# A change to a kernel

A Trainium2 kernel in Tile for eight cores. Each change is traced through the code before it is run; then its result is given, and at the end why.

## The inputs

From the reference program:

~~~python
kernel_name = 'mk_sandwich_d1_jaxref_r8_2d8a92'
~~~

The reference program's inputs, by name, type and shape, before any split over the cores:

~~~text
L0_attn_x: bfloat16 [2, 1024, 128]
L0_attn_w_in: bfloat16 [384, 128]
L0_attn_kernel_offsets: bfloat16 [16, 16]
L0_attn_kernel_amplitudes: bfloat16 [16, 16]
L0_attn_kernel_sharpness: bfloat16 [16, 16]
L0_ffn_ln1_w: bfloat16 [128]
L0_ffn_ln1_b: bfloat16 [128]
L0_ffn_w_qkv: bfloat16 [128, 384]
L0_ffn_w_proj: bfloat16 [128, 128]
L0_ffn_ln2_w: bfloat16 [128]
L0_ffn_ln2_b: bfloat16 [128]
L0_ffn_gate_w: bfloat16 [128, 8]
L0_ffn_gate_b: bfloat16 [8]
L0_ffn_w1: bfloat16 [8, 128, 512]
L0_ffn_w2: bfloat16 [8, 512, 128]
~~~

## The kernel

This version passes the check below. Lines that stand in the diff are not repeated here, as marked.

~~~python
# ... lines 1 to 14 stand in the diff
NREL = 1152
WLEN = 136
# ... lines 17 to 102 stand in the diff
            mv = sm.tile([128, 2], F32, name="mv", tag="mv")
            nc.vector.bn_aggr(out=mv[:], in_=st[:])
# ... lines 105 to 233 stand in the diff
            nc.vector.tensor_tensor(out=x1[:], in0=x1[:], in1=xq[b][:], op=ALU.add)
            mv1, r1 = ln_stats(x1[:], "b")
            u = const.tile([128, 128], F32, name=f"u_{b}")
            nc.vector.tensor_scalar(out=u[:], in0=x1[:], scalar1=mv1[:, 0:1], scalar2=r1[:], op0=ALU.subtract, op1=ALU.mult)
            mv2, r2 = ln_stats(u[:], "c")
            xh = wk.tile([128, 128], BF, name="xh")
# ... lines 240 to 341 stand in the diff
            nc.vector.tensor_tensor(out=ob[:], in0=x3[:], in1=x1s[b][:], op=ALU.add)
# ... lines 343 to 348 stand in the diff
~~~

## The check

Each version is built for the chip and then run in the instruction-level simulator with its race detector on. The run must end, and the outputs must be finite and agree with the reference within bounds. A version can fail by a data race, a semaphore race, a deadlock, NaN or inf, wrong values, a read of memory that it has not written, or a refusal by the build. The simulator fills memory that was never written with NaN and refuses most reads of bytes that still belong to an earlier tile. Tile gives a tile its slot at its first write; tiles of one tag take their slots in the order in which the code first writes them, while other ready work may be reordered; a deadlock over slots is found when the kernel is built. The race detector takes semaphore waits and drains, with what follows from them, as order. Queue order serves between TensorE's matmuls and transposes, except in the row-tile case below; on another engine it does not order a compute instruction's write after an earlier compute instruction's read, whatever the distance. It also counts as data races, when nothing orders them, two engines on one PSUM bank and 32-partition quadrant, reads included; two matmuls from different row tiles of one tiling mode into one bank and quadrant; and two Pool instructions in which different Q7 cores both read or both write the same 16 partitions, the cores being counted from each operand's start partition. A wait on an engine's compute instruction covers its earlier compute instructions. Most reads of SBUF or PSUM bytes last written under another tensor's name are refused, padding included.

## Change 1, to the kernel above

~~~diff
--- before.py
+++ after.py
@@ -1,14 +1,14 @@
 import numpy as np
+import ml_dtypes
 import concourse.bass as bass
 from concourse import mybir
+from contextlib import ExitStack
 F32 = mybir.dt.float32
 BF = mybir.dt.bfloat16
-I32 = mybir.dt.int32
 U32 = mybir.dt.uint32
 ACT = mybir.ActivationFunctionType
 ALU = mybir.AluOpType
-AX = mybir.AxisListType
-H, HD, D, L, B = 16, 8, 128, 1024, 2
+H, L, B = 16, 1024, 2
 EPS = 1e-5
 SC = 1.0 / np.sqrt(8.0)
 NE, HID = 8, 512
@@ -17,86 +17,97 @@
 GROUPS = [list(range(8))]
 def input_shard_spec():
     return {}
-def _const_table():
-    t = np.zeros((128, 128 + 128 + 4 + 32 + 8), np.float32)
+def _bf_table():
+    t = np.zeros((128, 128 + 128 + 16), np.float32)
     p = np.arange(128)
     t[:, 0:128] = np.eye(128)
     t[:, 128:256] = np.eye(128)[::-1]
-    t[p, 256 + (p % 32) // 8] = 1.0
-    t[p, 260 + p // 16] = 1.0
-    t[p, 260 + 16 + 8 + p // 16] = 1.0
-    t[:, 292:300] = np.arange(8)[None, :]
+    t[p, 256 + p // 8] = 1.0
+    return t.astype(ml_dtypes.bfloat16)
+def _f32_table():
+    t = np.zeros((128, 128 + 8 + 8), np.float32)
+    p = np.arange(128)
+    t[:, 0:128] = np.eye(128)
+    t[p, 128 + p // 16] = 1.0
+    t[:, 136:144] = np.arange(8)[None, :]
     return t
 def kernel(tc, ins, outs):
     nc = tc.nc
     ins = {k: v[tuple(slice(None) for _ in v.shape)] for k, v in ins.items()}
     x = ins["L0_attn_x"]
     out = outs[0]
-    from contextlib import ExitStack
     with ExitStack() as es:
         const = es.enter_context(tc.tile_pool(name="const", bufs=1))
-        sm = es.enter_context(tc.tile_pool(name="sm", bufs=2))
+        sm = es.enter_context(tc.tile_pool(name="sm", bufs=3))
         wk = es.enter_context(tc.tile_pool(name="wk", bufs=2))
-        pp = es.enter_context(tc.tile_pool(name="pp", bufs=6))
+        pp = es.enter_context(tc.tile_pool(name="pp", bufs=16))
         dr = es.enter_context(tc.tile_pool(name="dr", bufs=1, space=bass.MemoryType.DRAM))
         psS = es.enter_context(tc.tile_pool(name="psS", bufs=2, space=bass.MemoryType.PSUM))
-        psO = es.enter_context(tc.tile_pool(name="psO", bufs=1, space=bass.MemoryType.PSUM))
-        psM = es.enter_context(tc.tile_pool(name="psM", bufs=1, space=bass.MemoryType.PSUM))
+        psO = es.enter_context(tc.tile_pool(name="psO", bufs=2, space=bass.MemoryType.PSUM))
+        psM = es.enter_context(tc.tile_pool(name="psM", bufs=2, space=bass.MemoryType.PSUM))
         pid_sp = nc.sync.partition_id()
         pid_pool = nc.gpsimd.partition_id()
-        xa, xq = [], []
-        for b in range(B):
-            t = const.tile([128, 8, 128], BF, name=f"xa{b}")
-            xa.append(t)
-            t = const.tile([128, 128], BF, name=f"xq{b}")
-            xq.append(t)
-        ctab_f = const.tile([128, 300], F32, name="ctab_f")
-        ctab = const.tile([128, 300], BF, name="ctab")
+        xa0 = const.tile([128, 8, 128], BF, name="xa0")
+        xq = [const.tile([128, 128], BF, name=f"xq{b}") for b in range(B)]
+        xk1 = const.tile([128, 128], BF, name="xk1")
+        ctab = const.tile([128, 272], BF, name="ctab")
+        ftab = const.tile([128, 144], F32, name="ftab")
         win = const.tile([128, 3, 128], BF, name="win")
-        off = const.tile([128, 2], BF, name="off")
-        shp = const.tile([128, 2], BF, name="shp")
-        amp = const.tile([128, 2], BF, name="amp")
+        kp3 = const.tile([128, 3, 2], BF, name="kp3")
         wqkv = const.tile([128, 384], BF, name="wqkv")
         wproj = const.tile([128, 128], BF, name="wproj")
         gw = const.tile([128, 8], BF, name="gw")
         w1 = const.tile([128, NE, HID], BF, name="w1")
         w2 = const.tile([128, 4, NE, 128], BF, name="w2")
         ln1 = const.tile([128, 2], BF, name="ln1")
+        ln2 = const.tile([128, 2], BF, name="ln2")
         ln2w = const.tile([128, 128], BF, name="ln2w")
         ln2b = const.tile([128, 128], BF, name="ln2b")
         gb = const.tile([128, 8], BF, name="gb")
-        tabd = nc.inline_tensor(_const_table(), name="ctabd")
-        nc.sync.dma_start(out=xa[0][:], in_=x[0].rearrange("(p k) d -> p k d", k=8))
-        nc.scalar.dma_start(out=ctab_f[:], in_=tabd[:, :])
-        nc.scalar.dma_start(out=win[:], in_=ins["L0_attn_w_in"].rearrange("(t e) d -> e t d", e=128))
+        btab = nc.inline_tensor(_bf_table(), name="btabd")
+        ftabd = nc.inline_tensor(_f32_table(), name="ftabd")
+        nc.sync.dma_start(out=xa0[:], in_=x[0].rearrange("(p k) d -> p k d", k=8))
         with nc.allow_non_contiguous_dma(reason="tiny"):
-            for t, n in ((off, "offsets"), (shp, "sharpness"), (amp, "amplitudes")):
-                nc.gpsimd.dma_start(out=t[:], in_=ins[f"L0_attn_kernel_{n}"].flatten().rearrange("(g p) -> p g", p=128))
-        for b in range(B):
-            nc.sync.dma_start(out=xq[b][:], in_=x[b, bass.ds(pid_sp * 128, 128), :])
-        nc.scalar.dma_start(out=xa[1][:], in_=x[1].rearrange("(p k) d -> p k d", k=8))
-        nc.sync.dma_start(out=wqkv[:], in_=ins["L0_ffn_w_qkv"][:, :])
+            for i, n in enumerate(("offsets", "sharpness", "amplitudes")):
+                nc.scalar.dma_start(out=kp3[:, i, :], in_=ins[f"L0_attn_kernel_{n}"].flatten().rearrange("(g p) -> p g", p=128))
+        nc.sync.dma_start(out=xq[0][:], in_=x[0, bass.ds(pid_sp * 128, 128), :])
+        nc.scalar.dma_start(out=ctab[:], in_=btab[:, :])
+        nc.sync.dma_start(out=win[:], in_=ins["L0_attn_w_in"].rearrange("(t e) d -> e t d", e=128))
+        nc.sync.dma_start(out=ftab[:], in_=ftabd[:, :])
+        nc.sync.dma_start(out=xq[1][:], in_=x[1, bass.ds(pid_sp * 128, 128), :])
+        nc.sync.dma_start(out=xk1[:], in_=x[1].rearrange("(p k) d -> p k d", k=8)[:, bass.ds(pid_sp, 1), :].rearrange("p o d -> p (o d)"))
+        nc.sync.dma_start(out=wqkv[:], in_=ins["L0_ffn_w_qkv"])
         with nc.allow_non_contiguous_dma(reason="tiny"):
             nc.sync.dma_start(out=ln1[:, 0:1], in_=ins["L0_ffn_ln1_w"].unsqueeze(1))
             nc.sync.dma_start(out=ln1[:, 1:2], in_=ins["L0_ffn_ln1_b"].unsqueeze(1))
-        nc.sync.dma_start(out=wproj[:], in_=ins["L0_ffn_w_proj"][:, :])
-        nc.sync.dma_start(out=gw[:], in_=ins["L0_ffn_gate_w"][:, :])
+            nc.sync.dma_start(out=ln2[:, 0:1], in_=ins["L0_ffn_ln2_w"].unsqueeze(1))
+            nc.sync.dma_start(out=ln2[:, 1:2], in_=ins["L0_ffn_ln2_b"].unsqueeze(1))
+        nc.sync.dma_start(out=wproj[:], in_=ins["L0_ffn_w_proj"])
+        nc.sync.dma_start(out=gw[:], in_=ins["L0_ffn_gate_w"])
         nc.sync.dma_start(out=ln2w[:], in_=ins["L0_ffn_ln2_w"].unsqueeze(0).to_broadcast([128, 128]))
         nc.sync.dma_start(out=ln2b[:], in_=ins["L0_ffn_ln2_b"].unsqueeze(0).to_broadcast([128, 128]))
         nc.sync.dma_start(out=gb[:], in_=ins["L0_ffn_gate_b"].unsqueeze(0).to_broadcast([128, 8]))
-        nc.sync.dma_start(out=w1[:], in_=ins["L0_ffn_w1"].rearrange("e d h -> d e h"))
-        for e in range(NE):
-            nc.sync.dma_start(out=w2[:, :, e, :], in_=ins["L0_ffn_w2"][e].rearrange("(c p) d -> p c d", p=128))
-        nc.vector.tensor_copy(ctab[:], ctab_f[:])
+        def load_moe():
+            nc.sync.dma_start(out=w1[:], in_=ins["L0_ffn_w1"].rearrange("e d h -> d e h"))
+            for e in range(NE):
+                nc.sync.dma_start(out=w2[:, :, e, :], in_=ins["L0_ffn_w2"][e].rearrange("(c p) d -> p c d", p=128))
         ident = ctab[:, 0:128]
         rev = ctab[:, 128:256]
-        qmask = ctab_f[:, 256:260]
-        identf = ctab_f[:, 0:128]
-        iota8 = ctab_f[:, 292:300]
+        mask16 = ctab[:, 256:272]
+        identf = ftab[:, 0:128]
+        iota8 = ftab[:, 136:144]
         nhalf = const.tile([128, 8], F32, name="nhalf")
         nc.gpsimd.memset(nhalf[:], -0.5)
-        def rsqrt(o, v, n):
-            nc.gpsimd.tensor_tensor(out=o, in0=v, in1=nhalf[:, 0:n], op=ALU.pow)
+        nfi = const.tile([128, NREL], F32, name="nfi")
+        nc.gpsimd.iota(nfi[:], pattern=[[1, NREL]], base=0, channel_multiplier=0, allow_small_or_imprecise_dtypes=True)
+        base8 = const.tile([128, 8], F32, name="base8")
+        nc.gpsimd.iota(base8[:], pattern=[[128, 8]], base=-1023, channel_multiplier=0, allow_small_or_imprecise_dtypes=True)
+        mybase = const.tile([128, 1], F32, name="mybase")
+        nc.gpsimd.tensor_copy(mybase[:], base8[:, bass.ds(pid_pool, 1)])
+        qmask = const.tile([128, 8, 128, 2], BF, name="qmask")
+        for i in range(4):
+            nc.gpsimd.tensor_copy(
+                qmask[:, 2 * i:2 * i + 2], mask16[:, 4 * i:4 * i + 4].rearrange("p (a b) -> p a b", b=2).unsqueeze(2).to_broadcast([128, 2, 128, 2]))
         def ln_stats(src, tag):
             st = sm.tile([128, 6], F32, name="st", tag="st")
             nc.vector.bn_stats(out=st[:], in_=src)
@@ -105,129 +116,142 @@
             ve = sm.tile([128, 1], F32, name="ve", tag="ve")
             nc.vector.tensor_scalar_add(ve[:], mv[:, 1:2], EPS)
             r = sm.tile([128, 1], F32, name="r", tag="r" + tag)
-            rsqrt(r[:], ve[:], 1)
+            nc.gpsimd.tensor_tensor(out=r[:], in0=ve[:], in1=nhalf[:, 0:1], op=ALU.pow)
             return mv, r
-        nfi = const.tile([128, NREL], F32, name="nfi")
-        nc.gpsimd.iota(nfi[:], pattern=[[1, NREL]], base=0, channel_multiplier=0, allow_small_or_imprecise_dtypes=True)
-        base8 = const.tile([128, 8], F32, name="base8")
-        nc.gpsimd.iota(base8[:], pattern=[[128, 8]], base=-1023, channel_multiplier=0, allow_small_or_imprecise_dtypes=True)
-        mybase = const.tile([128, 1], F32, name="mybase")
-        nc.gpsimd.tensor_copy(mybase[:], base8[:, bass.ds(pid_pool, 1)])
         nb = const.tile([128, 2], F32, name="nb")
-        nc.vector.tensor_scalar(out=nb[:], in0=off[:], scalar1=-1.0, scalar2=mybase[:], op0=ALU.mult, op1=ALU.add)
         nsh = const.tile([128, 2], F32, name="nsh")
-        nc.vector.scalar_tensor_tensor(out=nsh[:], in0=shp[:], scalar=-1.0, in1=shp[:], op0=ALU.mult, op1=ALU.min)
         ampf = const.tile([128, 2], F32, name="ampf")
-        nc.vector.tensor_copy(ampf[:], amp[:])
-        A = const.tile([128, 2, 16], BF, name="A")
+        nc.vector.scalar_tensor_tensor(out=nsh[:], in0=kp3[:, 1, :], scalar=-1.0, in1=kp3[:, 1, :], op0=ALU.mult, op1=ALU.min)
+        nc.vector.tensor_copy(ampf[:], kp3[:, 2, :])
+        nc.vector.tensor_scalar(out=nb[:], in0=kp3[:, 0, :], scalar1=-1.0, scalar2=mybase[:], op0=ALU.mult, op1=ALU.add)
+        A = const.tile([128, 2, 8], BF, name="A")
         G = const.tile([128, 2, NREL], BF, name="G")
         for g in range(2):
-            nc.vector.tensor_scalar(out=A[:, g, :], in0=ctab_f[:, 260 + 16 * g:276 + 16 * g], scalar1=ampf[:, g:g + 1], scalar2=None, op0=ALU.mult)
+            nc.vector.tensor_scalar(out=A[:, g, :], in0=ftab[:, 128:136], scalar1=ampf[:, g:g + 1], scalar2=None, op0=ALU.mult)
+        for g in range(2):
             sq = wk.tile([128, NREL], F32, name="sq")
             nc.scalar.activation(sq[:], nfi[:], ACT.Square, bias=nb[:, g:g + 1])
             nc.scalar.activation(G[:, g, :], sq[:], ACT.Exp, scale=nsh[:, g:g + 1])
-        E16 = const.tile([16, NREL], BF, name="E16")
-        for c in range(3):
-            bp = psM.tile([16, 384], F32, name="bp", tag="m0")
+        W = const.tile([128, 8, WLEN, 2], BF, name="W")
+        def bias_tail():
+            bp = psM.tile([128, 9, 16], F32, name="bp", tag="m")
+            Gv = G[:].rearrange("p g (n c) -> p g n c", c=9)
             for g in range(2):
-                nc.tensor.matmul(bp[:], A[:, g, :], G[:, g, c * 384:(c + 1) * 384], start=(g == 0), stop=(g == 1))
-            nc.scalar.activation(E16[:, c * 384:(c + 1) * 384], bp[:], ACT.Exp)
-        Ed = dr.tile([16, NREL], BF, name="Ed")
-        nc.sync.dma_start(out=Ed[:], in_=E16[:])
-        W = []
-        for par in range(2):
-            w = const.tile([128, H, WLEN], BF, name=f"W{par}")
-            src = Ed[:, :]
-            ap = bass.AP(tensor=src.tensor, offset=src.offset + par, ap=[[8, 128], [NREL, 16], [1, WLEN if par == 0 else WLEN - 1]])
-            nc.sync.dma_start(out=w[:, :, 0:(WLEN if par == 0 else WLEN - 1)], in_=ap)
-            W.append(w)
+                for c in range(9):
+                    nc.tensor.matmul(bp[:, c, 8 * g:8 * g + 8], Gv[:, g, :, c], A[:, g, :], start=True, stop=True)
+            E = const.tile([128, 8, 9, 2], BF, name="E")
+            nc.scalar.activation(E[:].rearrange("p a c b -> p c a b"), bp[:].rearrange("p c (a b) -> p c a b", b=2), ACT.Exp)
+            Ed = dr.tile([8, NREL, 2], BF, name="Ed")
+            with nc.allow_non_contiguous_dma(reason="36 byte rows"):
+                nc.sync.dma_start(out=Ed[:].rearrange("a (p c) b -> p a (c b)", c=9), in_=E[:].rearrange("p a c b -> p a (c b)"))
+            src = Ed[:]
+            ap = bass.AP(tensor=src.tensor, offset=src.offset, ap=[[16, 128], [2 * NREL, 8], [1, 2 * WLEN]])
+            nc.sync.dma_start(out=W[:].rearrange("p a m b -> p a (m b)"), in_=ap)
         wT = const.tile([128, 3, 128], BF, name="wT")
-        tp = psM.tile([128, 3, 128], BF, name="tp", tag="m0")
+        tp = psM.tile([128, 3, 128], BF, name="tp", tag="m")
         for i in range(3):
             nc.tensor.transpose(tp[:, i, :], win[:, i, :], ident)
         nc.vector.tensor_copy(wT[:], tp[:])
         def make_qbd(qT_ps, tag):
-            q = const.tile([128, 4, 128], BF, name="qbd" + tag)
-            nc.vector.tensor_tensor(
-                out=q[:],
-                in0=qT_ps.unsqueeze(1).to_broadcast([128, 4, 128]),
-                in1=qmask.unsqueeze(2).to_broadcast([128, 4, 128]),
-                op=ALU.mult,
-            )
+            q2 = wk.tile([128, 128, 2], BF, name="q2")
+            nc.vector.tensor_copy(q2[:], qT_ps.unsqueeze(2).to_broadcast([128, 128, 2]))
+            q = const.tile([128, 8, 256], BF, name="qbd" + tag)
+            for i in range(4):
+                nc.vector.tensor_tensor(
+                    out=q[:, 2 * i:2 * i + 2, :],
+                    in0=q2[:].rearrange("p q b -> p (q b)").unsqueeze(1).to_broadcast([128, 2, 256]),
+                    in1=qmask[:, 2 * i:2 * i + 2].rearrange("p a q b -> p a (q b)"),
+                    op=ALU.mult,
+                )
             return q
-        def attention(kt_of, v_of, qbd, bias, tag):
+        def attention(kt_of, v_of, qbd, bias, res):
             o = psO.tile([128, H, 9], F32, name="o", tag="o")
             for kt in range(8):
                 ktile = kt_of(kt)
                 vt = v_of(kt)
                 for half in range(2):
-                    s = psS.tile([128, 8, 128], F32, name="s", tag="s")
+                    s = psS.tile([128, 4, 256], F32, name="s", tag="s")
                     for gg in range(2):
-                        g = 2 * half + gg
-                        nc.tensor.matmul(
-                            s[:, 4 * gg:4 * gg + 4, :], ktile[32 * g:32 * g + 32, :], qbd[32 * g:32 * g + 32, :, :],
-                            start=True, stop=True,
-                        )
-                    p = pp.tile([128, 8, 128], BF, name="p", tag="p")
-                    nc.scalar.activation(p[:], s[:], ACT.Exp, scale=float(SC))
+                        a = 4 * half + 2 * gg
+                        nc.tensor.matmul(s[:, 2 * gg:2 * gg + 2, :], ktile, qbd[:, a:a + 2, :], start=True, stop=True)
+                    p = pp.tile([128, 4, 128, 2], BF, name="p", tag="p")
+                    nc.scalar.activation(p[:].rearrange("p a q b -> p a (q b)"), s[:], ACT.Exp, scale=float(SC))
                     if bias:
                         sh = 7 - kt
-                        wv = W[sh % 2][:, 8 * half:8 * half + 8, (sh - sh % 2):(sh - sh % 2) + 128]
-                        nc.vector.tensor_tensor(out=p[:], in0=p[:], in1=wv, op=ALU.mult)
+                        nc.vector.tensor_tensor(out=p[:], in0=p[:], in1=W[:, 4 * half:4 * half + 4, sh:sh + 128, :], op=ALU.mult)
                     for hh in range(8):
                         h = 8 * half + hh
                         nc.tensor.matmul(
-                            o[:, h, :], p[:, hh, :], vt[:, h, :],
+                            o[:, h, :], p[:, hh // 2, :, hh % 2], vt[:, h, :],
                             start=(kt == 0 and h == 0), stop=(kt == 7 and h == 15), skip_group_check=True,
                         )
+                    yield
             li = sm.tile([128, H], F32, name="li")
             nc.vector.reciprocal(li[:], o[:, :, 8])
-            att = wk.tile([128, 128], F32, name="att")
+            att = wk.tile([128, 128], F32 if bias else BF, name="att")
             nc.vector.tensor_tensor(
                 out=att[:].rearrange("p (h d) -> p h d", d=8), in0=o[:, :, 0:8],
                 in1=li[:].unsqueeze(2).to_broadcast([128, H, 8]), op=ALU.mult,
             )
-            return att
-        def prep1(b):
-            st = wk.tile([128, 9, 6], F32, name="pst")
-            mv = wk.tile([128, 9, 2], F32, name="pmv")
-            for k in range(9):
-                src = xa[b][:, k, :] if k < 8 else xq[b][:]
-                nc.vector.bn_stats(out=st[:, k, :], in_=src)
+            res.append(att)
+        def prep_xT(srcs, mats, pool_apply):
+            n = len(srcs)
+            st = wk.tile([128, 3, 6], F32, name="pst")
+            mv = wk.tile([128, 3, 2], F32, name="pmv")
+            for k in range(n):
+                nc.vector.bn_stats(out=st[:, k, :], in_=srcs[k])
+            for k in range(n):
                 nc.vector.bn_aggr(out=mv[:, k, :], in_=st[:, k, :])
-            rs = wk.tile([128, 9], F32, name="prs")
-            ve = wk.tile([128, 9], F32, name="pve")
-            nc.vector.tensor_scalar_add(ve[:], mv[:, :, 1], EPS)
-            nc.gpsimd.tensor_tensor(out=rs[:, 0:8], in0=ve[:, 0:8], in1=nhalf[:], op=ALU.pow)
-            nc.gpsimd.tensor_tensor(out=rs[:, 8:9], in0=ve[:, 8:9], in1=nhalf[:, 0:1], op=ALU.pow)
-            xT = wk.tile([128, 9, 128], BF, name="xT")
-            for grp in ((0, 1, 2, 3, 4, 5, 6, 7), (8,)):
-                tpx = psM.tile([128, len(grp), 128], BF, name="tpx", tag="m0")
-                for n, k in enumerate(grp):
-                    xn = wk.tile([128, 128], BF, name="xn")
-                    src = xa[b][:, k, :] if k < 8 else xq[b][:]
-                    nc.vector.tensor_scalar(out=xn[:], in0=src, scalar1=mv[:, k, 0:1], scalar2=rs[:, k:k + 1], op0=ALU.subtract, op1=ALU.mult)
-                    nc.tensor.transpose(tpx[:, n, :], xn[:], rev if k < 8 else ident)
-                nc.vector.tensor_copy(xT[:, grp[0]:grp[-1] + 1, :], tpx[:])
-            KT = const.tile([128, 8, 128], BF, name=f"KT{b}")
-            Vx = const.tile([128, 8, H, 9], BF, name=f"Vx{b}")
-            nc.gpsimd.memset(Vx[:, :, :, 8:9], 1.0)
-            qp = psM.tile([128, 128], F32, name="qp", tag="m0")
-            nc.tensor.matmul(qp[:], wT[:, 2, :], xT[:, 8, :], start=True, stop=True)
-            qbd = make_qbd(qp[:], f"1{b}")
-            for c in range(2):
-                kp = psM.tile([128, 4, 128], F32, name="kp", tag="m1")
-                nc.tensor.matmul(kp[:], wT[:, 0, :], xT[:, 4 * c:4 * c + 4, :], start=True, stop=True)
-                nc.vector.tensor_copy(KT[:, 4 * c:4 * c + 4, :], kp[:])
-                vp = psM.tile([128, 4, 128], F32, name="vp", tag="m2")
-                for j in range(4):
-                    nc.tensor.matmul(vp[:, j, :], xT[:, 4 * c + j, :], wT[:, 1, :], start=True, stop=True)
-                nc.vector.tensor_copy(Vx[:, 4 * c:4 * c + 4, :, 0:8], vp[:].rearrange("p k (h d) -> p k h d", d=8))
-            return KT, Vx, qbd
-        x1s, us, pays, evs, qb2 = [], [], [], [], []
-        for b in range(B):
-            KT, Vx, qbd = prep1(b)
-            att = attention(lambda kt: KT[:, kt, :], lambda kt: Vx[:, kt, :, :], qbd, True, f"a{b}")
+            rs = wk.tile([128, 3], F32, name="prs")
+            ve = wk.tile([128, 3], F32, name="pve")
+            nc.vector.tensor_scalar_add(ve[:, 0:n], mv[:, 0:n, 1], EPS)
+            nc.gpsimd.tensor_tensor(out=rs[:, 0:n], in0=ve[:, 0:n], in1=nhalf[:, 0:n], op=ALU.pow)
+            tpx = psM.tile([128, 3, 128], BF, name="tpx", tag="m")
+            xT = wk.tile([128, 3, 128], BF, name="xT", bufs=3)
+            for k in range(n):
+                xn = wk.tile([128, 128], BF, name="xn", bufs=3)
+                eng = nc.gpsimd if pool_apply else nc.vector
+                eng.tensor_scalar(out=xn[:], in0=srcs[k], scalar1=mv[:, k, 0:1], scalar2=rs[:, k:k + 1], op0=ALU.subtract, op1=ALU.mult)
+                nc.tensor.transpose(tpx[:, k, :], xn[:], mats[k])
+            nc.vector.tensor_copy(xT[:, 0:n, :], tpx[:, 0:n, :])
+            return xT
+        KT0 = const.tile([128, 8, 128], BF, name="KT0")
+        Vx0 = const.tile([128, 8, H, 9], BF, name="Vx0")
+        nc.gpsimd.memset(Vx0[:, :, :, 8:9], 1.0)
+        pay = []
+        for i in range(3):
+            t = const.tile([128, 272], BF, name=f"pay{i}")
+            nc.gpsimd.memset(t[:, 128:272].rearrange("p (h d) -> p h d", d=9)[:, :, 8:9], 1.0)
+            pay.append(t)
+        ev = [const.tile([128, 8, 272], BF, name=f"ev{i}") for i in range(3)]
+        def kv0(xT, i0, kts):
+            n = len(kts)
+            kv = psM.tile([128, 4, 128], F32, name="kv", tag="m")
+            nc.tensor.matmul(kv[:, 0:n, :], wT[:, 0, :], xT[:, i0:i0 + n, :], start=True, stop=True)
+            for j in range(n):
+                nc.tensor.matmul(kv[:, 2 + j, :], xT[:, i0 + j, :], wT[:, 1, :], start=True, stop=True)
+            nc.vector.tensor_copy(KT0[:, kts[0]:kts[0] + n, :], kv[:, 0:n, :])
+            nc.vector.tensor_copy(Vx0[:, kts[0]:kts[0] + n, :, 0:8], kv[:, 2:2 + n, :].rearrange("p k (h d) -> p k h d", d=8))
+        def kvq_pay(i, kT_lhs, kT_rhs, v_lhs, v_rhs, q_lhs, q_rhs, tag):
+            kv = psM.tile([128, 3, 128], F32, name="kvq", tag="m")
+            nc.tensor.matmul(kv[:, 0, :], kT_lhs, kT_rhs, start=True, stop=True)
+            nc.tensor.matmul(kv[:, 1, :], v_lhs, v_rhs, start=True, stop=True)
+            nc.tensor.matmul(kv[:, 2, :], q_lhs, q_rhs, start=True, stop=True)
+            nc.vector.tensor_copy(pay[i][:, 0:128], kv[:, 0, :])
+            nc.vector.tensor_copy(pay[i][:, 128:272].rearrange("p (h d) -> p h d", d=9)[:, :, 0:8], kv[:, 1, :].rearrange("p (h d) -> p h d", d=8))
+            with tc.collective(replica_groups=GROUPS, shared_outs=[ev[i][:]], sems=1) as cc:
+                (recv,) = cc.sems
+                inc = cc.remote_dma_broadcast_einops(ev[i][:], pay[i][:], remote_sem=recv, repeat="R p f -> S p R f")
+                cc.wait_inc(recv, inc, acquire=[ev[i][:]])
+            return make_qbd(kv[:, 2, :], tag)
+        def ev_attention(i, qbd, bias, res):
+            return attention(
+                lambda kt: ev[i][:, kt, 0:128],
+                lambda kt: ev[i][:, kt, 128:272].rearrange("p (h d) -> p h d", d=9),
+                qbd, bias, res)
+        x1s, us, qb2 = [], [], []
+        ln1f = const.tile([128, 2], F32, name="ln1f")
+        def post1(b, att):
             mv, r = ln_stats(att[:], "a")
             x1 = const.tile([128, 128], F32, name=f"x1_{b}")
             nc.vector.tensor_scalar(out=x1[:], in0=att[:], scalar1=mv[:, 0:1], scalar2=r[:], op0=ALU.subtract, op1=ALU.mult)
@@ -240,102 +264,114 @@
             nc.vector.tensor_scalar(out=xh[:], in0=u[:], scalar1=mv2[:, 0:1], scalar2=r2[:], op0=ALU.subtract, op1=ALU.mult)
             x1s.append(x1)
             us.append(u)
-            tpu = psM.tile([128, 128], BF, name="tpu", tag="m0")
+            tpu = psM.tile([128, 128], BF, name="tpu", tag="m")
             nc.tensor.transpose(tpu[:], xh[:], ident)
-            ln1f = const.tile([128, 2], F32, name=f"ln1f{b}")
-            nc.vector.tensor_copy(ln1f[:], ln1[:])
             xnT = wk.tile([128, 128], BF, name="xnT")
             nc.vector.tensor_scalar(out=xnT[:], in0=tpu[:], scalar1=ln1f[:, 0:1], scalar2=ln1f[:, 1:2], op0=ALU.mult, op1=ALU.add)
-            pay = const.tile([128, 272], BF, name=f"pay{b}")
-            nc.gpsimd.memset(pay[:, 128:272].rearrange("p (h d) -> p h d", d=9)[:, :, 8:9], 1.0)
-            kp = psM.tile([128, 128], F32, name="kp2", tag="m1")
-            nc.tensor.matmul(kp[:], wqkv[:, 128:256], xnT[:], start=True, stop=True)
-            nc.vector.tensor_copy(pay[:, 0:128], kp[:])
-            vp = psM.tile([128, 128], F32, name="vp2", tag="m2")
-            nc.tensor.matmul(vp[:], xnT[:], wqkv[:, 256:384], start=True, stop=True)
-            nc.vector.tensor_copy(pay[:, 128:272].rearrange("p (h d) -> p h d", d=9)[:, :, 0:8], vp[:].rearrange("p (h d) -> p h d", d=8))
-            qp = psM.tile([128, 128], F32, name="qp2", tag="m0")
-            nc.tensor.matmul(qp[:], wqkv[:, 0:128], xnT[:], start=True, stop=True)
-            qb2.append(make_qbd(qp[:], f"2{b}"))
-            ev = const.tile([128, 8, 272], BF, name=f"ev{b}")
-            with tc.collective(replica_groups=GROUPS, shared_outs=[ev[:]], sems=1) as cc:
-                (recv,) = cc.sems
-                inc = cc.remote_dma_broadcast_einops(ev[:], pay[:], remote_sem=recv, repeat="R p f -> S p R f")
-                cc.wait_inc(recv, inc, acquire=[ev[:]])
-            evs.append(ev)
-        for b in range(B):
-            ev = evs[b]
-            att = attention(
-                lambda kt: ev[:, kt, 0:128],
-                lambda kt: ev[:, kt, 128:272].rearrange("p (h d) -> p h d", d=9),
-                qb2[b], False, f"m{b}")
-            attb = wk.tile([128, 128], BF, name="attb")
-            nc.vector.tensor_copy(attb[:], att[:])
-            tpy = psM.tile([128, 128], BF, name="tpy", tag="m0")
-            nc.tensor.transpose(tpy[:], attb[:], ident)
+            qb2.append(kvq_pay(1 + b, wqkv[:, 128:256], xnT[:], xnT[:], wqkv[:, 256:384], wqkv[:, 0:128], xnT[:], f"2{b}"))
+        gwc = const.tile([128, 8], F32, name="gwc")
+        gbias = const.tile([128, 8], F32, name="gbias")
+        def gate_consts():
+            ln2f = const.tile([128, 2], F32, name="ln2f")
+            nc.vector.tensor_copy(ln2f[:], ln2[:])
+            gws = wk.tile([128, 8], F32, name="gws")
+            nc.vector.tensor_scalar(out=gws[:], in0=gw[:], scalar1=ln2f[:, 0:1], scalar2=None, op0=ALU.mult)
+            mean1 = const.tile([128, 128], F32, name="mean1")
+            nc.gpsimd.memset(mean1[:], 1.0 / 128)
+            bcol = wk.tile([128, 128], F32, name="bcol")
+            nc.vector.tensor_copy(bcol[:], ln2f[:, 1:2].to_broadcast([128, 128]))
+            gwf = wk.tile([128, 8], F32, name="gwf")
+            nc.vector.tensor_copy(gwf[:], gw[:])
+            cp = psM.tile([128, 2, 8], F32, name="cp", tag="m")
+            nc.tensor.matmul(cp[:, 0, :], mean1[:], gws[:], start=True, stop=True)
+            nc.tensor.matmul(cp[:, 1, :], bcol[:], gwf[:], start=True, stop=True)
+            nc.vector.tensor_tensor(out=gwc[:], in0=gws[:], in1=cp[:, 0, :], op=ALU.subtract)
+            nc.vector.tensor_tensor(out=gbias[:], in0=gb[:], in1=cp[:, 1, :], op=ALU.add)
+        def tail(b, att, last):
+            tpy = psM.tile([128, 128], BF, name="tpy", tag="m")
+            nc.tensor.transpose(tpy[:], att[:], ident)
             yT = wk.tile([128, 128], BF, name="yT")
             nc.vector.tensor_copy(yT[:], tpy[:])
-            pj = psM.tile([128, 128], F32, name="pj", tag="m1")
+            yield
+            pj = psM.tile([128, 128], F32, name="pj", tag="m")
             nc.tensor.matmul(pj[:], yT[:], wproj[:], start=True, stop=True)
             x2 = wk.tile([128, 128], F32, name="x2")
             nc.vector.tensor_tensor(out=x2[:], in0=pj[:], in1=us[b][:], op=ALU.add)
+            tpf = psM.tile([128, 128], F32, name="tpf", tag="m")
+            nc.tensor.transpose(tpf[:], x2[:], identf)
             mv, r = ln_stats(x2[:], "d")
-            xf = wk.tile([128, 128], F32, name="xf")
-            nc.vector.tensor_scalar(out=xf[:], in0=x2[:], scalar1=mv[:, 0:1], scalar2=r[:], op0=ALU.subtract, op1=ALU.mult)
-            nc.vector.tensor_tensor(out=xf[:], in0=xf[:], in1=ln2w[:], op=ALU.mult)
-            nc.vector.tensor_tensor(out=xf[:], in0=xf[:], in1=ln2b[:], op=ALU.add)
-            xfb = wk.tile([128, 128], BF, name="xfb")
-            nc.vector.tensor_copy(xfb[:], xf[:])
-            tpf = psM.tile([128, 128], F32, name="tpf", tag="m0")
-            nc.tensor.transpose(tpf[:], xf[:], identf)
             xfT = wk.tile([128, 128], F32, name="xfT")
             nc.vector.tensor_copy(xfT[:], tpf[:])
-            gwf = const.tile([128, 8], F32, name=f"gwf{b}")
-            nc.vector.tensor_copy(gwf[:], gw[:])
-            lg = psM.tile([128, 8], F32, name="lg", tag="m1")
-            nc.tensor.matmul(lg[:], xfT[:], gwf[:], start=True, stop=True)
+            lg = psM.tile([128, 8], F32, name="lg", tag="m")
+            nc.tensor.matmul(lg[:], xfT[:], gwc[:], start=True, stop=True)
+            yield
+            xf = wk.tile([128, 128], F32, name="xf")
             lgs = wk.tile([128, 8], F32, name="lgs")
-            nc.vector.tensor_tensor(out=lgs[:], in0=lg[:], in1=gb[:], op=ALU.add)
+            nc.vector.scalar_tensor_tensor(out=lgs[:], in0=lg[:], scalar=r[:], in1=gbias[:], op0=ALU.mult, op1=ALU.add)
             mx = wk.tile([128, 8], F32, name="mx")
             nc.vector.max(out=mx[:], in_=lgs[:])
+            nc.vector.tensor_scalar(out=xf[:], in0=x2[:], scalar1=mv[:, 0:1], scalar2=r[:], op0=ALU.subtract, op1=ALU.mult)
             ix = wk.tile([128, 8], U32, name="ix")
             nc.vector.max_index(out=ix[:], in_max=mx[:], in_values=lgs[:])
+            nc.vector.tensor_tensor(out=xf[:], in0=xf[:], in1=ln2w[:], op=ALU.mult)
             ixf = wk.tile([128, 1], F32, name="ixf")
             nc.vector.tensor_copy(ixf[:], ix[:, 0:1])
+            xfb = wk.tile([128, 128], BF, name="xfb")
+            nc.vector.tensor_tensor(out=xfb[:], in0=xf[:], in1=ln2b[:], op=ALU.add)
             oh = wk.tile([128, 8], F32, name="oh")
             nc.vector.tensor_scalar(out=oh[:], in0=iota8, scalar1=ixf[:], scalar2=None, op0=ALU.is_equal)
             dg = wk.tile([128, 8, 128], BF, name="dg")
             for e in range(8):
-                nc.vector.tensor_scalar(out=dg[:, e, :], in0=ident, scalar1=oh[:, e:e + 1], scalar2=None, op0=ALU.mult)
+                if last and e % 3 == 2:
+                    nc.scalar.activation(dg[:, e, :], ident, ACT.Copy, scale=oh[:, e:e + 1])
+                else:
+                    nc.vector.tensor_scalar(out=dg[:, e, :], in0=ident, scalar1=oh[:, e:e + 1], scalar2=None, op0=ALU.mult)
+            yield
             xm = wk.tile([128, 8, 128], BF, name="xm")
             for c in range(2):
-                xmp = psM.tile([128, 4, 128], F32, name="xmp", tag="m2")
+                xmp = psM.tile([128, 4, 128], F32, name="xmp", tag="m")
                 nc.tensor.matmul(xmp[:], xfb[:], dg[:, 4 * c:4 * c + 4, :], start=True, stop=True)
-                nc.vector.tensor_copy(xm[:, 4 * c:4 * c + 4, :], xmp[:])
+                if last and c == 0:
+                    nc.scalar.copy(xm[:, 4 * c:4 * c + 4, :], xmp[:])
+                else:
+                    nc.vector.tensor_copy(xm[:, 4 * c:4 * c + 4, :], xmp[:])
+            yield
             hT = wk.tile([128, 4, 128], BF, name="hT")
-            hp = psM.tile([128, 4, 128], F32, name="hp", tag="m0")
+            hp = psM.tile([128, 4, 128], F32, name="hp", tag="m")
             for c in range(4):
                 for e in range(8):
                     nc.tensor.matmul(hp[:, c, :], w1[:, e, 128 * c:128 * c + 128], xm[:, e, :], start=(e == 0), stop=(e == 7))
-            hsq = wk.tile([128, 4, 128], F32, name="hsq")
-            nc.scalar.activation(hsq[:], hp[:], ACT.Square)
-            C0 = float(np.sqrt(2.0 / np.pi))
-            nc.vector.tensor_scalar(out=hsq[:], in0=hsq[:], scalar1=C0 * 0.044715, scalar2=C0, op0=ALU.mult, op1=ALU.add)
-            nc.vector.tensor_tensor(out=hsq[:], in0=hp[:], in1=hsq[:], op=ALU.mult)
-            th = wk.tile([128, 4, 128], F32, name="th")
-            nc.scalar.activation(th[:], hsq[:], ACT.Tanh)
-            nc.vector.scalar_tensor_tensor(out=hT[:], in0=th[:], scalar=1.0, in1=hp[:], op0=ALU.add, op1=ALU.mult)
+                yield
+            if last:
+                for c in range(2):
+                    nc.scalar.activation(hT[:, 2 * c:2 * c + 2, :], hp[:, 2 * c:2 * c + 2, :], ACT.Gelu_apprx_tanh)
+                hs = 1.0
+            else:
+                C0 = float(np.sqrt(2.0 / np.pi))
+                hb = wk.tile([128, 4, 128], F32, name="hb")
+                nc.vector.tensor_copy(hb[:], hp[:])
+                hsq = wk.tile([128, 4, 128], F32, name="hsq")
+                nc.vector.tensor_tensor(out=hsq[:], in0=hb[:], in1=hb[:], op=ALU.mult)
+                nc.vector.tensor_scalar(out=hsq[:], in0=hsq[:], scalar1=C0 * 0.044715, scalar2=C0, op0=ALU.mult, op1=ALU.add)
+                nc.vector.tensor_tensor(out=hsq[:], in0=hb[:], in1=hsq[:], op=ALU.mult)
+                yield
+                th = wk.tile([128, 4, 128], F32, name="th")
+                nc.scalar.activation(th[:], hsq[:], ACT.Tanh)
+                nc.vector.scalar_tensor_tensor(out=hT[:], in0=th[:], scalar=1.0, in1=hb[:], op0=ALU.add, op1=ALU.mult)
+                hs = 0.5
+            yield
             ym = wk.tile([128, 8, 128], BF, name="ym")
             for half in range(2):
-                yp = psM.tile([128, 4, 128], F32, name="yp", tag=f"m{1 + half}")
+                yp = psM.tile([128, 4, 128], F32, name="yp", tag="m")
                 for c in range(4):
                     nc.tensor.matmul(yp[:], hT[:, c, :], w2[:, c, 4 * half:4 * half + 4, :], start=(c == 0), stop=(c == 3))
                 nc.vector.tensor_tensor(out=ym[:, 4 * half:4 * half + 4, :], in0=yp[:], in1=oh[:, 4 * half:4 * half + 4].unsqueeze(2).to_broadcast([128, 4, 128]), op=ALU.mult)
-            ys = psM.tile([128, 128], F32, name="ys", tag="m0")
+                yield
+            ys = psM.tile([128, 128], F32, name="ys", tag="m")
             for e in range(8):
                 nc.tensor.matmul(ys[:], ident, ym[:, e, :], start=(e == 0), stop=(e == 7))
             x3 = wk.tile([128, 128], F32, name="x3")
-            nc.vector.scalar_tensor_tensor(out=x3[:], in0=ys[:], scalar=0.5, in1=x2[:], op0=ALU.mult, op1=ALU.add)
+            nc.vector.scalar_tensor_tensor(out=x3[:], in0=ys[:], scalar=hs, in1=x2[:], op0=ALU.mult, op1=ALU.add)
             mv, r = ln_stats(x3[:], "e")
             nc.vector.tensor_scalar(out=x3[:], in0=x3[:], scalar1=mv[:, 0:1], scalar2=r[:], op0=ALU.subtract, op1=ALU.mult)
             ob = const.tile([128, 128], BF, name=f"ob{b}")
@@ -343,6 +379,55 @@
             og = const.tile([128, 8, 128], BF, name=f"og{b}")
             with tc.collective(replica_groups=GROUPS, shared_outs=[og[:]], sems=1) as cc:
                 (recv,) = cc.sems
-                inc = cc.remote_dma_broadcast_einops(og[:], ob[:], remote_sem=recv, repeat="R p f -> S p R f")
+                inc = cc.remote_dma_broadcast_einops(og[:], ob[:], remote_sem=recv, repeat="R (a b) f -> S (R a) b f", sizes={"b": 8})
                 cc.wait_inc(recv, inc, acquire=[og[:]])
-            nc.sync.dma_start(out=out[b].rearrange("(r p) d -> p r d", p=128), in_=og[:])
+            nc.sync.dma_start(out=out[b].rearrange("(p k) d -> p k d", k=8), in_=og[:])
+            yield
+        def run(gen, n=None):
+            k = 0
+            while n is None or k < n:
+                try:
+                    next(gen)
+                except StopIteration:
+                    return
+                k += 1
+        xT = prep_xT([xq[0][:], xa0[:, 0, :], xa0[:, 1, :]], [ident, rev, rev], False)
+        qp = psM.tile([128, 128], F32, name="qp", tag="m")
+        nc.tensor.matmul(qp[:], wT[:, 2, :], xT[:, 0, :], start=True, stop=True)
+        kv0(xT, 1, [0, 1])
+        qbd0 = make_qbd(qp[:], "10")
+        ra = []
+        a10 = attention(lambda kt: KT0[:, kt, :], lambda kt: Vx0[:, kt, :, :], qbd0, True, ra)
+        run(a10, 1)
+        bias_tail()
+        run(a10, 1)
+        for g in range(1, 4):
+            xT = prep_xT([xa0[:, 2 * g, :], xa0[:, 2 * g + 1, :]], [rev, rev], True)
+            kv0(xT, 0, [2 * g, 2 * g + 1])
+            run(a10, 2)
+        xT = prep_xT([xq[1][:], xk1[:]], [ident, rev], True)
+        qbd1 = kvq_pay(0, wT[:, 0, :], xT[:, 1, :], xT[:, 1, :], wT[:, 1, :], wT[:, 2, :], xT[:, 0, :], "11")
+        nc.vector.tensor_copy(ln1f[:], ln1[:])
+        load_moe()
+        run(a10)
+        rb = []
+        a11 = ev_attention(0, qbd1, True, rb)
+        run(a11, 4)
+        post1(0, ra[0])
+        run(a11, 4)
+        gate_consts()
+        run(a11)
+        rc, rd = [], []
+        a20 = ev_attention(1, qb2[0], False, rc)
+        run(a20, 2)
+        post1(1, rb[0])
+        run(a20)
+        a21 = ev_attention(2, qb2[1], False, rd)
+        run(a21, 1)
+        t0 = tail(0, rc[0], False)
+        for _ in range(14):
+            run(t0, 1)
+            run(a21, 1)
+        run(t0)
+        run(a21)
+        run(tail(1, rd[0], True))
~~~

### Trace

1. The hunks, in the diff's order.
- Imports; `H, L, B`; `I32` and `AX` go.
- One f32 table becomes `_bf_table` (272 columns) and `_f32_table` (144 columns).
- Pools: `sm` 3, `pp` 16, `psO` 2, `psM` 2 with the single tag `"m"`.
- Loads: `xa0`, `xq`, `xk1`, `ctab`, `ftab`, `kp3`, `ln2`; `w1` and `w2` move into `load_moe`.
- Pool constants: `nfi`, `base8`, `mybase`, and a new `qmask` [128, 8, 128, 2].
- Bias: `A` [128, 2, 8], and one `W` [128, 8, 136, 2] in place of two; the path through `E` and `Ed` moves into `bias_tail()`.
- `make_qbd` gives [128, 8, 256]; `attention` becomes a generator.
- `prep_xT`, `kv0`, `kvq_pay`, `pay` and `ev` ×3, `post1`, `gate_consts`, and `tail` as a generator.
- The output layout, and a driver that interleaves generators through `run`.

2. PSUM space. `s` is 4·256·4 = 4096 B, two banks; two slots make 4. `o` is 16·9·4 = 576 B, one bank; two slots make 2. The largest tile under `"m"` is 4·128·4 = 2048 B, one bank; two slots make 2. The sum is 8 of 8 banks. It fits.

3. SBUF space. The large items are `pp` 16·2048 = 32768 B, four `qbd` of 4096, `ev` 3·4352, `w1` and `w2` 8192 each, `sq` 2·4608, `dg`/`xm`/`ym` 12288 and `hb`/`hsq`/`th` 12288, with `W`, `G`, `nfi` and `qmask` near 4.5 KiB each. That is about 145 KB with the small tiles, far below the roughly 208 KiB that the Trainium skill gives in "SBUF — State Buffer".

4. Do the score matmuls stay legal without row tiles? `s[:, 2*gg:2*gg+2, :]` is 512 fp32 columns, one bank, at `gg`·2048 B. `ktile` is [128, 128], and `qbd[:, a:a+2, :]` holds q times `mask16`, whose column h is 1 for p // 8 == h. With h = 2a + b the full contraction leaves head h only. The old row-tile slices `32 * g` are gone, so no row-tile conflict arises from them.

5. Does the accumulation in `o` survive? `start=(kt == 0 and h == 0)` fires once for each tile. On "PSUM — Partial Sum Buffer" that clears the bits of the whole bank, and later heads overwrite on first touch and add afterwards. The columns 9h to 9h+8 are disjoint, and each `o` has its own bank. In `bias_tail` every matmul has `start=True`, but none adds to an earlier one, so cleared bits do no harm.

6. Bias indices. `Gv` splits 1152 as n·9 + c, n < 128. `E[p, a, c, b]` goes to `Ed[a, 9p + c, b]`. The read `[[16, 128], [2 * NREL, 8], [1, 2 * WLEN]]` gives W[p, a, m, b] = Ed[a, 8p + m, b]; the last row is 8·127 + 135 = 1151, in bounds. With sh = 7 for kt = 0 the slice is 7:135, and with kt = 7 it is 0:128, both inside 136. The values are right once they are there.

7. Who writes `W`, and when? `W = const.tile([128, 8, WLEN, 2], BF, name="W")` only declares it. The single write under that name is `nc.sync.dma_start(out=W[:].rearrange("p a m b -> p a (m b)"), in_=ap)`, inside `bias_tail`. No memset of `W` is printed.

8. Who reads `W` first? The driver has, in this order:
`a10 = attention(lambda kt: KT0[:, kt, :], ..., qbd0, True, ra)`
`run(a10, 1)`
`bias_tail()`
`run(a10, 1)`.
`run(a10, 1)` calls `next` once. The generator starts with kt = 0, half = 0: two score matmuls, the `Exp` into `p`, then, since `bias` is `True`, sh = 7 and `nc.vector.tensor_tensor(out=p[:], in0=p[:], in1=W[:, 4 * half:4 * half + 4, sh:sh + 128, :], op=ALU.mult)`. The eight value matmuls follow, and only then comes `yield`.

9. Could the `yield` stand before the multiply? It is indented with the `for hh` loop inside the `half` loop, after that loop, so the multiply is part of the first trip. Could `bias_tail` have run earlier? Its definition contains no call, and the only call printed follows that `run`. The first trip thus reads `W[:, 0:4, 7:135, :]` before any instruction that writes it has been issued.

10. Could the scheduler put the write in front? Dependences follow the order of the code: a read that precedes the DMA makes the DMA wait for the read, not the reverse. Moving the write ahead would break that write-after-read. Furthermore a tile takes its slot at its first write, and at this read `W` has none. Bytes that a previous owner left would be refused, and never-written bytes are NaN. The second trip (half = 1, `W[:, 4:8, ...]`) comes after `bias_tail` and is sound; so is kt = 7.

11. The same question for the other operands of that first trip. `KT0[:, 0:2]` and `Vx0[:, 0:2, :, 0:8]` come from `kv0(xT, 1, [0, 1])` before it; the ones column comes from the Pool memset; `qbd0` from `make_qbd`. Those are written. In the middle, g = 1 prepares tiles 2 and 3 and then runs two trips, which are kt = 1, already there. The last of `run(a10)` needs tiles up to 7, written at g = 3.

12. Remaining moved reads, briefly. `ln1f` is copied before `post1`. `w1` and `w2` load before `tail`. `gwc` and `gbias` come from `gate_consts`, called before `t0`. `ra[0]` is appended when `run(a10)` exhausts the generator, and `rb[0]` at `run(a11)`, each before its use; `rc[0]` follows `run(a20)`. `post1` number 0 appends `qb2[0]` before `a20`, and number 1 appends `qb2[1]` before `a21`. No further early read shows.

13. Weighing. Space, banks and indices close. The read of `W` in the first trip is certain on every schedule that keeps the code's order, and it precedes any wrong value or NaN in an output. Whether it shows when the tile is read without a slot or as a read of unwritten bytes in the simulator, its nature is the same. The forecast is a failure by a read of memory never written.

Verdict before the run: it reads memory that it has not written, or goes out of bounds (chance of passing: 4 in 100).

### Result

The version read memory that it had not written, or went out of bounds.

~~~text
concourse.bass_interp.WorkerFailure: Worker process crashed during simulation: 1 (exit code 1), 2 (exit code 1), 3 (exit code 1), 4 (exit code 1), 5 (exit code 1), 6 (exit code 1), 7 (exit code 1), 8 (exit code 1)
Worker 1 raised RuntimeError: Attempt to read data for sbuf tensor W_188 (id: 36) accessed memory that's uninitialized
(The other workers' errors are in this exception's `raised`, and on stderr.)
~~~

## Trying a fix

Steps 7 to 9 found this fault: the tensor in the message, `W_188`, is the tile `W`, whose only DMA stands in `bias_tail()`, called one `run(a10, 1)` too late. The repair must issue that DMA before the first trip; swapping the two calls does so.

~~~diff
--- before.py
+++ after.py
@@ -399,6 +399,6 @@
         ra = []
         a10 = attention(lambda kt: KT0[:, kt, :], lambda kt: Vx0[:, kt, :, :], qbd0, True, ra)
+        bias_tail()
         run(a10, 1)
-        bias_tail()
         run(a10, 1)
         for g in range(1, 4):
~~~

The DMA into `W` now precedes every multiply by `W`, so each such read waits for it, and it fills all 136 columns. The first trip takes no slot under tag `"m"`, so the order of slots in `psM` stays as built, with 8 of 8 banks. The remaining risk is a race or wrong value in the later collectives or tails that the crash hid; the trace found none. Chance of passing: 83 in 100.

The patched version passed the check.

The run confirms the forecast: with `bias_tail()` ahead of the first `run(a10, 1)` the fault is cured, and neither a race nor a wrong value showed behind it. The patched version was not run on a chip. It gives up a small part of the interleaving: the first trip's scores and `Exp` no longer precede the bias path in the code's order.

## Why change 1 failed

In code without run-time loops, as here, Tile makes a read wait only for a write traced before it; one traced later is ordered behind the read. That follows from the code and the message. Before the change both tables were filled in straight code, ahead of any call of `attention`. A chip would be harmed: by the code, kt = 0, half = 0 would multiply `p` by whatever those SBUF bytes held, and the products would flow into `o` (not run).

The trace in hindsight. The forecast was right. Step 8 decided it, following one `next` to the multiply; step 9 closed the way out through the position of the `yield`; both hold. Step 6's numbers recount: 8·127 + 135 = 1151, slice 7:135 at kt = 0, 0:128 at kt = 7. Step 13 left two forms open, a tile without a slot and unwritten bytes; the message settles on the latter. Step 3's total is false: the printed tiles come to about 166 KB (`const` near 84, `wk` near 49, `pp` near 33), not 145 KB; that is still below 208 KiB, so its conclusion stands. The pass of the patched version agrees with the conclusions of steps 2 to 6 and 11 to 12 as far as the simulator goes.

To carry over. When straight code becomes Python generators advanced by hand, list which instructions each `next` emits, and check that the bytes each one reads were written earlier in the order of the code: before the driver, by an earlier call in it, or earlier in the same `next`.
